# Visiting order of the node chunks in the plan and the merge, the merge's store counts, and the start-up of the node pass buffers

A Trainium2 kernel in raw Bass, reviewed for correctness before it was run.

## The reference

~~~python
import numpy as np
import jax
import jax.numpy as jnp
def _softmax(x, axis=-1):
    return jax.nn.softmax(x, axis=axis)
def _gelu(x):
    return jax.nn.gelu(x, approximate=True)
def _silu(x):
    return jax.nn.silu(x)
def _sigmoid(x):
    return jax.nn.sigmoid(x)
def _layernorm(x, axis=-1, eps=1e-05):
    m = jnp.mean(x, axis=axis, keepdims=True)
    v = jnp.var(x, axis=axis, keepdims=True)
    return (x - m) / jnp.sqrt(v + eps)
def _scatter_add(tgt, idx, src, axis=0):
    return tgt.at[idx].add(src)
def _segment_sum(src, seg, n):
    return jax.ops.segment_sum(src, seg, n)
kernel_name = 'mk_gnn_preln_d4_gnn_r32_5ce2f7'
def setup_inputs(seed: int=0):
    np.random.seed(seed)
    _w = jnp.asarray
    def _rec_inputs():
        import jax
        import jax.numpy as jnp
        _gk = jax.random.key(seed)
        x = -0.0006008 + 1.001 * jax.random.normal(jax.random.fold_in(_gk, 1), (50000, 256), jnp.float32)
        src = jax.random.randint(jax.random.fold_in(_gk, 2), (50000,), 0, 50000, jnp.int32)
        dst = jnp.minimum((50000 * jax.random.uniform(jax.random.fold_in(_gk, 3), (50000,)) ** 2.0).astype(jnp.int32), 49999)
        _o = jnp.argsort(dst, stable=True)
        src = src[_o]
        dst = dst[_o]
        edge_attr_2 = jax.random.uniform(jax.random.fold_in(_gk, 12), (50000, 2), jnp.float32, 0.0, 1)
        edge_weight = jax.random.uniform(jax.random.fold_in(_gk, 14), (50000,), jnp.float32, 0.0, 1)
        return (x, src, dst, edge_attr_2, edge_weight)
    x, src, dst, edge_attr_2, edge_weight = _rec_inputs()
    def _L0_gnn_setup():
        import jax, jax.numpy as jnp
        import numpy as np
        N_NODES = 10000
        N_EDGES = 10000
        D_IN = 256
        D_OUT = 256
        MAX_NORM = 0.95
        def _expmap0(u):
            un = jnp.linalg.norm(u, axis=-1, keepdims=True)
            un_c = jnp.maximum(un, 1e-15)
            return jnp.tanh(un_c) * u / un_c
        key = jax.random.key(seed)
        ks = jax.random.split(key, 7)
        x = jax.random.normal(ks[0], (N_NODES, D_IN), dtype=jnp.float32)
        edge_index = jax.random.randint(ks[1], (2, N_EDGES), 0, N_NODES, dtype=jnp.int64)
        W = jax.random.normal(ks[2], (D_OUT, D_IN), dtype=jnp.float32) * (1.0 / np.sqrt(D_IN))
        b = jax.random.normal(ks[3], (D_OUT,), dtype=jnp.float32) * 0.02
        mag_w = jax.random.normal(ks[4], (1, D_IN), dtype=jnp.float32) * 0.02
        mag_b = jax.random.normal(ks[5], (1,), dtype=jnp.float32) * 0.02
        attn_w = jax.random.normal(ks[6], (1, 2 * D_OUT), dtype=jnp.float32) * (1.0 / np.sqrt(2 * D_OUT))
        return {'x': x, 'edge_index': edge_index, 'W': W, 'b': b, 'mag_w': mag_w, 'mag_b': mag_b, 'attn_w': attn_w}
    _L0_gnn_all = _L0_gnn_setup()
    _L0_gnn_in = {k: v for k, v in _L0_gnn_all.items() if k in ('W', 'b', 'mag_w', 'mag_b', 'attn_w')}
    del _L0_gnn_all
    def _L1_gnn_setup():
        import jax, jax.numpy as jnp
        import numpy as np
        N_NODES = 3125
        N_EDGES = 100000
        D_IN = 256
        D_OUT = 256
        key = jax.random.key(seed)
        k1, k2, k3, k4, k5, k6 = jax.random.split(key, 6)
        x = jax.random.normal(k1, (N_NODES, D_IN), dtype=jnp.float32)
        edge_src = jax.random.randint(k2, (N_EDGES,), 0, N_NODES, dtype=jnp.int64)
        edge_dst = jax.random.randint(k3, (N_EDGES,), 0, N_NODES, dtype=jnp.int64)
        adj_vals = jax.random.uniform(k4, (N_EDGES,), dtype=jnp.float32)
        bound = 2.0 * np.sqrt(6.0 / (D_IN + D_OUT))
        w_nbr = jax.random.uniform(k5, (D_IN, D_OUT), dtype=jnp.float32, minval=-bound, maxval=bound)
        w_own = jax.random.uniform(k6, (D_IN, D_OUT), dtype=jnp.float32, minval=-bound, maxval=bound)
        bias = jnp.zeros((D_OUT,), dtype=jnp.float32)
        return {'x': x, 'edge_src': edge_src, 'edge_dst': edge_dst, 'adj_vals': adj_vals, 'w_nbr': w_nbr, 'w_own': w_own, 'bias': bias}
    _L1_gnn_all = _L1_gnn_setup()
    _L1_gnn_in = {k: v for k, v in _L1_gnn_all.items() if k in ('w_nbr', 'w_own', 'bias')}
    del _L1_gnn_all
    def _L2_gnn_setup():
        import jax, jax.numpy as jnp
        import numpy as np
        N_NODES = 10000
        N_EDGES = 10000
        D_IN = 256
        D_OUT = 256
        NEG_SLOPE = 0.2
        key = jax.random.key(seed)
        ks = jax.random.split(key, 8)
        feature = jax.random.normal(ks[0], (N_NODES, D_IN), dtype=jnp.float32)
        src = jax.random.randint(ks[1], (N_EDGES,), 0, N_NODES, dtype=jnp.int32)
        dst = jax.random.randint(ks[2], (N_EDGES,), 0, N_NODES, dtype=jnp.int32)
        s = 1.0 / np.sqrt(D_IN)
        W_s = jax.random.normal(ks[3], (D_OUT, D_IN), dtype=jnp.float32) * s
        W_t = jax.random.normal(ks[4], (D_OUT, D_IN), dtype=jnp.float32) * s
        W_attn = jax.random.normal(ks[5], (1, D_OUT), dtype=jnp.float32) * (1.0 / np.sqrt(D_OUT))
        W_fc = jax.random.normal(ks[6], (D_OUT, D_IN), dtype=jnp.float32) * s
        b_fc = jnp.zeros((D_OUT,), dtype=jnp.float32)
        return {'feature': feature, 'src': src, 'dst': dst, 'W_s': W_s, 'W_t': W_t, 'W_attn': W_attn, 'W_fc': W_fc, 'b_fc': b_fc}
    _L2_gnn_all = _L2_gnn_setup()
    _L2_gnn_in = {k: v for k, v in _L2_gnn_all.items() if k in ('W_s', 'W_t', 'W_attn', 'W_fc', 'b_fc')}
    del _L2_gnn_all
    def _L3_gnn_setup():
        import jax, jax.numpy as jnp
        import numpy as np
        N_NODES = 3125
        N_EDGES = 50000
        IN_FEATS = 256
        OUT_FEATS = 64
        NUM_HEADS = 4
        key = jax.random.key(seed)
        k_h, k_adj, k_dir, k_wf, k_wr, k_af = jax.random.split(key, 6)
        h = jax.random.normal(k_h, (N_NODES, IN_FEATS), dtype=jnp.float32)
        adj = jax.random.randint(k_adj, (2, N_EDGES), 0, N_NODES, dtype=jnp.int64)
        bit = jax.random.randint(k_dir, (N_EDGES,), 0, 2).astype(jnp.float32)
        direction = jnp.stack([bit, 1.0 - bit], axis=1)
        s_w = float(np.sqrt(6.0 / (IN_FEATS + OUT_FEATS)))
        s_a = float(np.sqrt(6.0 / (NUM_HEADS + OUT_FEATS)))
        W_forward = jax.random.uniform(k_wf, (OUT_FEATS, IN_FEATS), jnp.float32, -s_w, s_w)
        W_reverse = jax.random.uniform(k_wr, (OUT_FEATS, IN_FEATS), jnp.float32, -s_w, s_w)
        attn_forward = jax.random.uniform(k_af, (1, NUM_HEADS, OUT_FEATS), jnp.float32, -s_a, s_a)
        return {'h': h, 'adj': adj, 'direction': direction, 'W_forward': W_forward, 'W_reverse': W_reverse, 'attn_forward': attn_forward}
    _L3_gnn_all = _L3_gnn_setup()
    _L3_gnn_in = {k: v for k, v in _L3_gnn_all.items() if k in ('W_forward', 'W_reverse', 'attn_forward')}
    del _L3_gnn_all
    return {'x': x, 'src': src, 'dst': dst, 'edge_attr_2': edge_attr_2, 'edge_weight': edge_weight, 'L0_gnn_W': _L0_gnn_in['W'], 'L0_gnn_b': _L0_gnn_in['b'], 'L0_gnn_mag_w': _L0_gnn_in['mag_w'], 'L0_gnn_mag_b': _L0_gnn_in['mag_b'], 'L0_gnn_attn_w': _L0_gnn_in['attn_w'], 'L1_gnn_w_nbr': _L1_gnn_in['w_nbr'], 'L1_gnn_w_own': _L1_gnn_in['w_own'], 'L1_gnn_bias': _L1_gnn_in['bias'], 'L2_gnn_W_s': _L2_gnn_in['W_s'], 'L2_gnn_W_t': _L2_gnn_in['W_t'], 'L2_gnn_W_attn': _L2_gnn_in['W_attn'], 'L2_gnn_W_fc': _L2_gnn_in['W_fc'], 'L2_gnn_b_fc': _L2_gnn_in['b_fc'], 'L3_gnn_W_forward': _L3_gnn_in['W_forward'], 'L3_gnn_W_reverse': _L3_gnn_in['W_reverse'], 'L3_gnn_attn_forward': _L3_gnn_in['attn_forward']}
def reference(x, src, dst, edge_attr_2, edge_weight, L0_gnn_W, L0_gnn_b, L0_gnn_mag_w, L0_gnn_mag_b, L0_gnn_attn_w, L1_gnn_w_nbr, L1_gnn_w_own, L1_gnn_bias, L2_gnn_W_s, L2_gnn_W_t, L2_gnn_W_attn, L2_gnn_W_fc, L2_gnn_b_fc, L3_gnn_W_forward, L3_gnn_W_reverse, L3_gnn_attn_forward):
    import jax
    import jax.numpy as jnp
    def _L0_gnn_ref(x, edge_index, W, b, mag_w, mag_b, attn_w):
        import jax, jax.numpy as jnp
        import numpy as np
        N_NODES = 10000
        N_EDGES = 10000
        D_IN = 256
        D_OUT = 256
        MAX_NORM = 0.95
        def _expmap0(u):
            un = jnp.linalg.norm(u, axis=-1, keepdims=True)
            un_c = jnp.maximum(un, 1e-15)
            return jnp.tanh(un_c) * u / un_c
        N = x.shape[0]
        F_out = W.shape[0]
        h_raw = x @ W.T + b
        h_dir = h_raw / jnp.maximum(jnp.linalg.norm(h_raw, axis=-1, keepdims=True), 1e-12)
        h_mag = jax.nn.sigmoid(x @ mag_w.T + mag_b) * 1.5
        h = h_dir * h_mag
        src, tgt = (edge_index[0], edge_index[1])
        h_src = h[src]
        h_tgt = h[tgt]
        a_s, a_t = (attn_w[0, :F_out], attn_w[0, F_out:])
        scores = h_src @ a_s + h_tgt @ a_t
        mx = jnp.maximum(jax.ops.segment_max(scores, tgt, num_segments=N), -1000000000.0)
        ex = jnp.exp(scores - mx[tgt])
        se = jax.ops.segment_sum(ex, tgt, num_segments=N)
        attn_weights = ex / (se[tgt] + 1e-10)
        agg = jax.ops.segment_sum(h_src * attn_weights[:, None], tgt, num_segments=N)
        h_combined = h + agg
        h_poincare = _expmap0(h_combined)
        norms = jnp.linalg.norm(h_poincare, axis=1, keepdims=True)
        return jnp.where(norms > MAX_NORM, h_poincare * (MAX_NORM / (norms + 1e-08)), h_poincare)
    def _L1_gnn_ref(x, edge_src, edge_dst, adj_vals, w_nbr, w_own, bias):
        import jax, jax.numpy as jnp
        import numpy as np
        N_NODES = 3125
        N_EDGES = 100000
        D_IN = 256
        D_OUT = 256
        h = x @ w_nbr
        msgs = adj_vals[:, None] * h[edge_src]
        agg = jax.ops.segment_sum(msgs, edge_dst, num_segments=x.shape[0])
        return agg + x @ w_own + bias
    def _L2_gnn_ref(feature, src, dst, W_s, W_t, W_attn, W_fc, b_fc):
        import jax, jax.numpy as jnp
        import numpy as np
        N_NODES = 10000
        N_EDGES = 10000
        D_IN = 256
        D_OUT = 256
        NEG_SLOPE = 0.2
        n = feature.shape[0]
        proj_s = feature @ W_s.T
        proj_t = feature @ W_t.T
        z = proj_s[src] + proj_t[dst]
        z = jnp.where(z >= 0, z, NEG_SLOPE * z)
        e = (z @ W_attn.T)[:, 0]
        m = jax.ops.segment_max(e, src, num_segments=n)
        m = jnp.where(jnp.isfinite(m), m, 0.0)
        e_exp = jnp.exp(e - m[src])
        denom = jax.ops.segment_sum(e_exp, src, num_segments=n)
        alpha = e_exp / denom[src]
        msg = feature[src] * alpha[:, None]
        agg = jax.ops.segment_sum(msg, dst, num_segments=n)
        return agg @ W_fc.T + b_fc
    def _L3_gnn_ref(h, adj, direction, W_forward, W_reverse, attn_forward):
        import jax, jax.numpy as jnp
        import numpy as np
        N_NODES = 3125
        N_EDGES = 50000
        IN_FEATS = 256
        OUT_FEATS = 64
        NUM_HEADS = 4
        N = h.shape[0]
        H = attn_forward.shape[1]
        h_fwd = h @ W_forward.T
        h_rev = h @ W_reverse.T
        src, dst = (adj[0], adj[1])
        messages = h_fwd[src] * direction[:, 0:1] + h_rev[src] * direction[:, 1:2]
        scores = jnp.einsum('ef,hf->eh', messages, attn_forward[0])
        scores = jax.nn.leaky_relu(scores, negative_slope=0.2)
        exp_scores = jnp.exp(scores - scores.max(axis=0, keepdims=True))
        sum_exp = jax.ops.segment_sum(exp_scores, dst, num_segments=N)
        norm = exp_scores / (sum_exp[dst] + 1e-10)
        outs = [jax.ops.segment_sum(messages * norm[:, hd:hd + 1], dst, num_segments=N) for hd in range(H)]
        out = jnp.stack(outs, axis=1)
        return out.reshape(N, -1)
    edge_index = jnp.stack([src, dst])
    h = jnp.maximum(_layernorm(x, axis=-1), 0.0)
    x = x + _L0_gnn_ref(h, edge_index, L0_gnn_W, L0_gnn_b, L0_gnn_mag_w, L0_gnn_mag_b, L0_gnn_attn_w)
    h = jnp.maximum(_layernorm(x, axis=-1), 0.0)
    x = x + _L1_gnn_ref(h, src, dst, edge_weight, L1_gnn_w_nbr, L1_gnn_w_own, L1_gnn_bias)
    h = jnp.maximum(_layernorm(x, axis=-1), 0.0)
    x = x + _L2_gnn_ref(h, src, dst, L2_gnn_W_s, L2_gnn_W_t, L2_gnn_W_attn, L2_gnn_W_fc, L2_gnn_b_fc)
    h = jnp.maximum(_layernorm(x, axis=-1), 0.0)
    x = x + _L3_gnn_ref(h, edge_index, edge_attr_2, L3_gnn_W_forward, L3_gnn_W_reverse, L3_gnn_attn_forward)
    return x
_drawn_inputs = setup_inputs
def setup_inputs(seed=0):
    import zlib
    import numpy as np
    out = dict(_drawn_inputs(seed))
    spreads = {'L1_gnn_bias': (0.0, 0.1), 'L2_gnn_b_fc': (0.0, 0.1)}
    factors = {'L0_gnn_b': 44.899, 'L0_gnn_mag_w': 85.48, 'L0_gnn_attn_w': 200.0, 'L2_gnn_W_s': 63.496}
    for name, (base, spread) in spreads.items():
        noise = np.random.default_rng([zlib.crc32(name.encode()), seed]).standard_normal(out[name].shape)
        drawn = base * np.exp(spread * noise) if base else spread * noise
        out[name] = jnp.asarray(drawn.astype(out[name].dtype))
    for name, factor in factors.items():
        out[name] = (out[name] * factor).astype(out[name].dtype)
    return out
~~~

## The kernel before

This version passed the check below.

Parts that the change does not touch are left out, as marked.

~~~python
from contextlib import ExitStack
import concourse.bass as bass
from concourse import mybir
ALU = mybir.AluOpType
ACT = mybir.ActivationFunctionType
AX = mybir.AxisListType
F32 = mybir.dt.float32
BF16 = mybir.dt.bfloat16
F16 = mybir.dt.float16
I32 = mybir.dt.int32
P = 128
U = 8
R = 16
BANKS = 8
D = 256
FAR = 1e30
class Phase:
    def __init__(self, nc, name):
        self.nc, self.name, self.sems, self.ctx = nc, name, [], ExitStack()
    def sb(self, name, shape, dt=F32):
        return self.ctx.enter_context(self.nc.sbuf_tensor(f"{self.name}_{name}", shape, dt))
    def ps(self, name, shape, dt=F32):
        return self.ctx.enter_context(self.nc.psum_tensor(f"{self.name}_{name}", shape, dt))
    def sem(self, name):
        self.sems.append(self.nc.alloc_semaphore(f"{self.name}_{name}"))
# ... lines 26 to 69 left out
def load_edges(nc, k, a, rows):
    ph = Phase(nc, "load")
    E, TC, B = k.E, k.TC, k.TC // P
# ... lines 73 to 98 left out
    with nc.Block() as block:
        @block.gpsimd
        def _(pool):
            nc.gpsimd.iota(prev_i[:], pattern=[[P * P, B]], base=-1, channel_multiplier=P).then_inc(preset, 1)
            for t in raw_i:
                nc.gpsimd.iota(t[:], pattern=[[P * P, B], [1, P]], base=0, channel_multiplier=P).then_inc(preset, 1)
        @block.sync
        def _(sp):
            sp.wait_ge(preset, 5)
            for at_rows, b, cols, at, n, w in runs():
                for field, t in ((a["src"], raw_i[0]), (a["dst"], raw_i[1]), (a["edge_weight"], raw[2])):
# ... lines 110 to 123 left out
        def _(dve):
            nc.vector.memset(raw[2][:], 0.0).then_inc(preset, 1)
            nc.vector.memset(pair[:], 0.0).then_inc(preset, 1)
            dve.wait_ge(landed, n_landed)
            for n in range(2):
# ... lines 129 to 156 left out
def rank_phase(nc, k, name, key, payload, width, target, only_if):
    ph = Phase(nc, name)
    NI, NT, NTH = k.NT // U, k.NT, k.NT
# ... lines 160 to 324 left out
def rank_sources(nc, k, pos_out, ends, table_src, score, rows_out):
    ph = Phase(nc, "rank_src")
    NT, NTH, BLOCKS, FOUR, TWO = k.NT, k.NT, k.NT // U, 4, 2 * U
    LATE = 15 * U
    START, GATHERED, B = NT - LATE, BLOCKS - LATE // U, k.TC // P
# ... lines 330 to 383 left out
    with nc.Block() as block:
# ... lines 385 to 546 left out
        def _(pool):
# ... lines 548 to 558 left out
            def keep(i):
# ... lines 560 to 562 left out
                nc.gpsimd.tensor_copy(late_src[:, m:m + U], of_src[:, half * U:half * U + U, D]).then_inc(late_kept, 1)
            def block_of(i, half, uses, late, stored_uses):
                at = half * U
                pool.wait_ge(indexed, 2 * (i + 1))
                pool.sem_inc(turn_pool, 1)
                if late is not None:
                    pool.wait_ge(scored, i)
                    pool.sem_inc(turn_pool, 1)
# ... lines 571 to 573 left out
                for j in range(at, at + U):
                    nc.gpsimd.indirect_dma_start(of_src[:, j, :], None, table_src,
                                                 bass.IndirectOffsetOnAxis(take_src[:, j:j + 1], 0)).then_inc(src_got[half], 16)
                if late is not None:
                    join(i - 1, 1 - half, late)
                index(i + 1, 1 - half)
                for j in range(at, at + U):
# ... lines 581 to 609 left out
def segments(nc, k, name, keys, rows, width, same_prev, same_next, whole, field=0):
    ph = Phase(nc, name)
    B = whole.shape[1]
    fields = keys.shape[1]
    got = ph.sb("got", [P, B, width, fields])
    key = got[:, :, :, field]
    prev, nxt = ph.sb("prev", [P, B]), ph.sb("next", [P, B])
    preset, landed, s_done = ph.sem("preset"), ph.sem("landed"), ph.sem("done")
    table = keys.rearrange("(r w) c -> r w c", w=width)
    n_dma = 0
# ... lines 620 to 622 left out
    with nc.Block() as block:
        @block.sync
        def _(sp):
            sp.wait_ge(preset, 3)
            for b in range(B):
                r, n = b * P, min(P, rows - b * P)
# ... lines 629 to 639 left out
        def _(dve):
            nc.vector.memset(got[:], -5.0).then_inc(preset, 1)
            nc.vector.memset(prev[:], -1.0).then_inc(preset, 1)
            nc.vector.memset(nxt[:], -2.0).then_inc(preset, 1)
            dve.wait_ge(landed, 16 * n_dma)
            last = width - 1
# ... lines 646 to 652 left out
def segment_reduce(nc, k, name, val, same_prev, same_next, whole, op, out):
    ph = Phase(nc, name)
    H, B, W = (1 if len(val.shape) == 3 else val.shape[1]), whole.shape[1], val.shape[-1]
# ... lines 656 to 662 left out
    ends = ph.sb("ends", [P, 6, B, H])
    total = ph.sb("total", [H, 2, B * P])
    go_rows = ph.sb("go_rows", [H, 2, B * P])
    carry_row = ph.sb("carry_row", [H, 2, B * P])
    carry = ph.sb("carry", [P, 2, B, H])
    p_rows = [ph.ps(f"rows{n}", [P, 512]) for n in range(6)]
    p_carry = ph.ps("p_carry", [P, 512])
    step_done, preset, go_ends, val_ends, carried, rows_in = (ph.sem(n) for n in (
        "step", "preset", "go_ends", "val_ends", "carried", "rows_in"))
    F, L, n = slice(0, W), W - 1, B * P
    def flat(t):
        return t.rearrange("p b w -> p (b w)")
    def values(t, h):
        return t[:] if len(t.shape) == 3 else t[:, h]
    def across(column):
        return column.rearrange("p (b o) -> p b o", o=1).to_broadcast([P, B, H])
    with nc.Block() as block:
        @block.gpsimd
        def _(pool):
            nc.gpsimd.memset(head_f[:], none).then_inc(preset, 1)
            nc.gpsimd.memset(head_b[:], none).then_inc(preset, 1)
            nc.gpsimd.memset(carry_row[:], none).then_inc(preset, 1)
            pool.wait_ge(preset, 3)
            nc.gpsimd.memset(head_f[:, :, 0:1], one).then_inc(preset, 1)
            nc.gpsimd.memset(head_b[:, :, L:W], one).then_inc(preset, 1)
        @block.vector
        def _(dve):
# ... lines 690 to 708 left out
            dve.sem_inc(val_ends, 1)
            dve.wait_ge(preset, 5)
            chain(nc.vector.tensor_tensor_scan(flat(lead_f[:]), flat(go_f[:]), flat(head_f[:]), none, step, join))
            chain(nc.vector.tensor_tensor_scan(flat(lead_b[:])[:, ::-1], flat(go_b[:])[:, ::-1], flat(head_b[:])[:, ::-1],
# ... lines 713 to 717 left out
            dve.wait_ge(rows_in, 2)
            chain(nc.vector.tensor_tensor_scan(total[:, 0, :], go_rows[:, 0, :], p_rows[0][0:H, 0:n], none, step, join))
            chain(nc.vector.tensor_tensor_scan(total[:, 1, ::-1], go_rows[:, 1, ::-1], p_rows[3][0:H, 0:n][:, ::-1],
                                               none, step, join))
            chain(nc.vector.tensor_tensor(carry_row[:, 0, 1:n], p_rows[2][0:H, 1:n], total[:, 0, 0:n - 1], step))
            chain(nc.vector.tensor_tensor(carry_row[:, 1, 0:n - 1], p_rows[5][0:H, 0:n - 1], total[:, 1, 1:n], step))
            dve.sem_inc(carried, 1)
            dve.wait_ge(rows_in, 3)
# ... lines 726 to 759 left out
def sorted_edges(nc, k, sorted_rows, dst_keys, src_row):
    ph = Phase(nc, "sorted")
    B, NT = k.TC // P, k.NT
    got = ph.sb("got", [P, B, P, 5])
    field = [{0: src_row, 1: k.dst_row, 2: k.weight_row}[n] if n in (0, 1, 2) else ph.sb(f"field{n}", [P, B, P]) for n in range(5)]
    turned = [ph.ps(f"turned{n}", [P, B * P]) for n in range(5)]
    preset, landed, split, turn, s_done, kept = (ph.sem(n) for n in ("preset", "landed", "split", "turn", "done", "kept"))
    with nc.Block() as block:
        @block.sync
        def _(sp):
            sp.wait_ge(preset, 1)
            for b in range(B):
                n = min(P, NT - b * P)
# ... lines 773 to 781 left out
        def _(dve):
            nc.vector.memset(got[:], 0.0).then_inc(preset, 1)
            dve.wait_ge(landed, 16 * B)
            for n in range(5):
# ... lines 786 to 794 left out
                    ins = nc.tensor.transpose(turned[n][:, b * P:(b + 1) * P], field[n][:, b, :], k.ident[:])
                ins.then_inc(turn, 1)
    ph.close()
def edge_columns(nc, k):
    ph = Phase(nc, "columns")
    step = ph.sem("step")
    with nc.Block() as block:
        @block.vector
        def _(dve):
            chain = Chain(dve, step)
            chain(nc.vector.tensor_copy(k.src_i[:], k.fields[:, :, 0]))
            chain(nc.vector.tensor_copy(k.dst_i[:], k.fields[:, :, 1]))
    ph.close()
G = 4
ROWS = G * P
CHUNKS = 14
CT = 28
def chunk_at(q):
    return q // 2 if q % 2 == 0 else CHUNKS - 1 - q // 2
class Steps(Chain):
    def __init__(self, engine, sem, turn, each):
        self.engine, self.sem, self.base, self.n, self.each = engine, sem, turn * each, 0, each
    def __call__(self, instruction):
        self.n += 1
        assert self.n <= self.each
        instruction.then_inc(self.sem, 1)
        self.engine.wait_ge(self.sem, self.base + self.n)
    def end(self):
        assert self.n == self.each, (self.n, self.each)
def group_rows(table, base, n=ROWS):
    return table[bass.ds(base, n), :].rearrange("(p g) f -> p g f", g=G)
def spread(column, n):
    return column.rearrange("p (g o) -> p g o", o=1).to_broadcast([P, G, n])
GATHER_LAG = 2
S = 4
class Group:
    def __init__(self, H, side, uses, groups):
# ... lines 832 to 839 left out
def pipeline(engine, groups, stages, apart=0, by_tile=False):
# ... lines 841 to 843 left out
    def step(i, c):
        live = []
        for lag, stage in stages:
            side = (c - lag) % S
            uses = i + (c - lag - side) // S
            H = uses * S + side
# ... lines 850 to 867 left out
def plan(nc, k, dst_row, src_row, tables):
    ph = Phase(nc, "plan")
    NT, B, K, V = k.NT, k.TC // P, k.K, k.V
    HALF = (K + 1) // 2
    SB = -(-K // P)
# ... lines 873 to 877 left out
    last_col, left = ph.sb("last_col", [P, B]), ph.sb("left", [P, NT])
    begin, until, length, upto, zeros = (ph.sb(n, [P, CHUNKS]) for n in ("begin", "until", "length", "upto", "zeros"))
    moved = ph.sb("moved", [P, 3, CHUNKS])
    turn_in, turned = ph.sb("turn_in", [P, 5, CHUNKS]), ph.sb("turned", [CHUNKS, 5, P])
    back, edge_back = ph.sb("back", [P, CHUNKS]), ph.sb("edge_back", [P, CHUNKS])
    hot_step, hot_edge = ph.sb("hot_step", [CHUNKS, 2 * HALF]), ph.sb("hot_edge", [CHUNKS, V])
    at_step, node = ph.sb("at_step", [P, 2 * HALF]), ph.sb("node", [P, 2 * HALF])
    node_place, edge_place = ph.sb("node_place", [1, 2 * HALF]), ph.sb("edge_place", [1, 2 * HALF])
# ... lines 886 to 901 left out
    with nc.Block() as block:
        @block.gpsimd
        def _(pool):
            nc.gpsimd.iota(wide_i[:], pattern=[[1, 2 * HALF]], base=0, channel_multiplier=0).then_inc(counted, 1)
            nc.gpsimd.iota(tile_i[:], pattern=[[P, B]], base=0, channel_multiplier=1).then_inc(counted, 1)
            nc.gpsimd.memset(zeros[:], 0.0).then_inc(counted, 1)
            for q in range(CHUNKS):
                c = chunk_at(q)
                nc.gpsimd.memset(moved[:, 1, q:q + 1], float(CT * (q - c))).then_inc(counted, 1)
# ... lines 911 to 920 left out
        def _(dve):
            chain = Chain(dve, step)
            dve.wait_ge(counted, 3 + 3 * CHUNKS)
            chain(nc.vector.tensor_copy(wide[:], wide_i[:]))
            chain(nc.vector.tensor_copy(tile[:], tile_i[:]))
            chain(nc.vector.tensor_copy(high_i[:], dst_row[:, :, P - 1]))
            chain(nc.vector.tensor_scalar(high_i[:], high_i[:], 7, None, ALU.logical_shift_right))
            chain(nc.vector.tensor_copy(high[:], high_i[:]))
            chain(nc.vector.tensor_scalar(last_col[:], tile[:], float(NT), FAR, ALU.is_ge, ALU.mult))
            chain(nc.vector.tensor_tensor(high[:], high[:], last_col[:], ALU.add))
            for b in range(B):
                ins = nc.vector.tensor_scalar(passed[b][:], wide[:, 0:k.TC], high[:, b:b + 1], None, ALU.is_ge)
            chain(ins)
            dve.sem_inc(passed_n, 1)
            dve.wait_ge(rowed, 1)
            chain(nc.vector.tensor_scalar(last_col[:], p_col[:, 0:B], float(NT - 1), None, ALU.min))
            chain(nc.vector.tensor_tensor(last_col[:], last_col[:], tile[:], ALU.add))
            chain(nc.vector.tensor_scalar(left[:], p_row[:, 0:NT], float(NT - 1), 1.0, ALU.min, ALU.add))
            chain(nc.vector.tensor_tensor(left[:], left[:], wide[:, 0:NT], ALU.add))
            chain(nc.vector.memset(begin[:, 0:1], 0.0))
            half = CHUNKS // 2
            last_of = left[:].rearrange("p (c t) -> p c t", t=CT)[:, :, CT - 1]
            nc.vector.tensor_copy(until[:, 0::2], last_of[:, 0:half])
            nc.vector.tensor_copy(until[:, 1::2], last_of[:, half:CHUNKS][:, ::-1])
            nc.vector.tensor_copy(begin[:, 2::2], last_of[:, 0:half - 1])
            chain(nc.vector.tensor_copy(begin[:, 1::2], last_of[:, half - 1:CHUNKS - 1][:, ::-1]))
            chain(nc.vector.tensor_tensor(length[:], until[:], begin[:], ALU.subtract))
            chain(nc.vector.tensor_tensor_scan(upto[:], length[:], zeros[:], 0.0, ALU.add, ALU.add))
            chain(nc.vector.tensor_tensor(turn_in[:, 0, :], upto[:], length[:], ALU.subtract))
            chain(nc.vector.tensor_tensor(moved[:, 0, :], begin[:], turn_in[:, 0, :], ALU.subtract))
            chain(nc.vector.tensor_tensor(turn_in[:, 1, :], turn_in[:, 0, :], back[:], ALU.subtract))
            chain(nc.vector.tensor_tensor(moved[:, 2, :], moved[:, 0, :], edge_back[:], ALU.add))
            nc.vector.tensor_copy(turn_in[:, 2:5, 0:1], moved[:, :, 0:1])
            chain(nc.vector.tensor_tensor(turn_in[:, 2:5, 1:CHUNKS], moved[:, :, 1:CHUNKS], moved[:, :, 0:CHUNKS - 1], ALU.subtract))
            dve.sem_inc(to_turn, 1)
            for q in range(CHUNKS):
                at = CT * chunk_at(q)
                fours = CT // G
                ins = nc.vector.tensor_scalar(flush_at[:, fours * q:fours * (q + 1)], left[0:1, at + G - 1:at + CT:G],
                                              moved[0:1, 0, q:q + 1], None, ALU.subtract)
            dve.wait_ge(turned_n, 1)
            chain(nc.vector.tensor_copy(turned[:, 0:2, :].rearrange("c n p -> c (n p)"), p_row[0:CHUNKS, 0:2 * P]))
            chain(nc.vector.tensor_copy(turned[:, 2:5, :].rearrange("c n p -> c (n p)"), p_col[0:CHUNKS, 0:3 * P]))
            nc.vector.tensor_scalar(hot_step[:], wide[0:CHUNKS, :], turned[:, 0, 0:1], None, ALU.is_ge)
            chain(nc.vector.tensor_scalar(hot_edge[:], wide[0:CHUNKS, 0:V], turned[:, 1, 0:1], None, ALU.is_ge))
            dve.sem_inc(hot_n, 1)
            dve.wait_ge(shifted, 1)
# ... lines 968 to 1027 left out
        def _(pe):
# ... lines 1029 to 1037 left out
            for n in range(5):
                to = p_row[0:CHUNKS, n * P:(n + 1) * P] if n < 2 else p_col[0:CHUNKS, (n - 2) * P:(n - 1) * P]
                ins = nc.tensor.transpose(to, turn_in[:, n, :], k.ident[:])
            ins.then_inc(turned_n, 1)
# ... lines 1042 to 1050 left out
            for n, h in enumerate(halves):
                nc.tensor.matmul(p_step[n][:, 0:HALF], turned[:, 3, :], hot_step[:, h], start=True, stop=True)
                ins = nc.tensor.matmul((p_row, p_col)[n][:, 0:HALF], k.ones[0:CHUNKS, :], hot_step[:, h], start=True, stop=True)
            ins.then_inc(placed, 1)
            pe.wait_ge(edge_hot, 1)
# ... lines 1056 to 1073 left out
def by_step(nc, k, name, rows, out):
    ph = Phase(nc, name)
    B, HALF = k.TC // P, (k.K + 1) // 2
# ... lines 1077 to 1103 left out
def merge(nc, k, name, base, out, table=None, weight=None, heads=None, ordered=None):
    ph = Phase(nc, name)
    NT, K, V, LAG = k.NT, k.K, k.V, 4
    HELD, TOTAL = (2, 2) if heads is not None else (14, 7)
# ... lines 1108 to 1114 left out
    held = [ph.sb(f"held{h}", [P, G, D]) for h in range(HELD)]
    total = [ph.sb(f"total{h}", [P, G, D]) for h in range(TOTAL)]
    banks = ph.ps("banks", [P, BANKS * 512])
    planned, opened, seeded, masked, clear, steps, kept, rows_ready, indexed, turn_pool, turn_sp = (ph.sem(n) for n in (
        "planned", "opened", "seeded", "masked", "clear", "steps", "kept", "rows_ready", "indexed", "turn_pool", "turn_sp"))
    held_got, put = ph.sem_per_slot("held_got", HELD), ph.sem_per_slot("put", TOTAL)
    row_in = ph.sem_per_slot("row_in", R // LAG) if heads is None else None
    small = "the plan makes its entries from masked tile numbers, so they lie in the ring and in the banks"
# ... lines 1123 to 1146 left out
    with nc.Block() as block:
# ... lines 1148 to 1204 left out
                    pe.wait_ge(clear, s + 1)
                    nc.tensor.matmul(banks[:, bass.ds(nc.s_assert_within(
                        at[2 * j + 1], 0, (BANKS - 1) * 512, skip_runtime_bounds_check_because=small), D)], mask[j][:], rows[:, bass.ds(at[2 * j], D)],
                                     start=False, stop=False, skip_group_check=True).then_inc(steps, 1)
            in_steps(pe, go)
        @block.scalar
        def _(act):
            TURN = 2 * CT // G
            class At:
                def __init__(self, i, w):
                    self.i, self.w = i + w // TURN, w % TURN
                    self.fixed = isinstance(i, int)
                    self.end = self.fixed and self.i >= groups // TURN
                    self.held, self.total, self.side = self.w % HELD, self.w % TOTAL, self.w % 2
                    self.held_uses = self.i * (TURN // HELD) + self.w // HELD
                    self.total_uses = self.i * (TURN // TOTAL) + self.w // TOTAL
                def group(self):
                    per = TURN // 2
                    return self.i * per + self.w if self.w < per else groups - per + (self.w - per) - self.i * per
                def later(self, n):
                    return At(self.i, self.w + n)
                def stored(self, uses):
                    late = out.shape[0] % P > 0 and self.total == (TURN - 1) % TOTAL and not (self.fixed and self.i == 0)
                    return 16 * (uses + 1) if late else 16 * uses
            def hold(q):
                if base.shape[1] == G * D:
                    act.dma_start(held[q.held][:].rearrange("p g f -> p (g f)"), turned_group(base, q.group())
                                  ).then_inc(held_got[q.held], 16)
                else:
                    act.dma_start(held[q.held][:], tile_rows(base, q.group() * ROWS)).then_inc(held_got[q.held], 16)
            def four_banks(q):
                first = q.side * G
                return banks[:, first * 512:(first + G) * 512].rearrange("p (n f) -> p n f", n=G)[:, :, 0:D]
            def seed(q):
                act.wait_ge(held_got[q.held], 16 * (q.held_uses + 1))
                nc.scalar.copy(four_banks(q), held[q.held][:]).then_inc(seeded, G)
            at = []
            def flush(q):
                H = q.i * TURN + q.w
                if q.w % 4 == 0:
                    at[:] = counts(act, flush_at, H, min(4, TURN - q.w))
                ahead = q.later(2)
                act.wait_ge(steps, at[q.w % 4])
                if not (q.fixed and q.total_uses == 0):
                    act.wait_ge(put[q.total], q.stored(q.total_uses))
                nc.scalar.copy(total[q.total][:], four_banks(q)).then_inc(kept, G)
                act.wait_ge(kept, H * G + G)
                if not ahead.end:
                    seed(ahead)
                rows_out = ROWS
                if out.shape[0] == k.N and q.fixed:
                    rows_out = max(0, min(ROWS, k.N - q.group() * ROWS))
                whole, part = rows_out // P, rows_out % P
                if out.shape[1] == G * D:
                    act.dma_start(turned_group(out, q.group()), total[q.total][:].rearrange("p g f -> p (g f)")
                                  ).then_inc(put[q.total], 16)
                elif whole:
                    act.dma_start(tile_rows(out, q.group() * ROWS, whole), total[q.total][:, 0:whole, :]).then_inc(put[q.total], 16)
                if part:
                    begin = q.group() * ROWS + whole * P
                    act.dma_start(out[begin:begin + part, :], total[q.total][0:part, whole, :]).then_inc(put[q.total], 16)
                coming = q.later(2 + HELD)
                if not coming.end:
# ... lines 1268 to 1272 left out
            for n in range(2):
                seed(At(0, n))
            for n in range(2, HELD):
                hold(At(0, n))
            act.wait_ge(seeded, 2 * G)
            for n in range(2):
                hold(At(0, HELD + n))
            act.wait_ge(planned, 16 * len(k.plan))
            turns = groups // TURN
            def turn(i):
                for w in range(TURN):
                    flush(At(i, w))
            turn(0)
            with act.Fori(1, turns - 2) as i:
                turn(i)
            turn(turns - 2)
            turn(turns - 1)
            for h in range(TOTAL):
                extra = out.shape[0] % P > 0 and h == (TURN - 1) % TOTAL
                act.wait_ge(put[h], 16 * (groups // TOTAL + extra))
        @block.gpsimd
        def _(pool):
            def index(t, slot):
                nc.gpsimd.tensor_copy(take_i[:, slot:slot + LAG], columns(k.src_v, t, LAG)).then_inc(indexed, 1)
            if table is not None:
                index(0, 0)
            pool.wait_ge(planned, 16 * len(k.plan))
            if ordered is not None:
                release(pool, turn_pool)
                return
            def block(c, i, j, first):
                t = i * R + j
                if table is not None:
                    index(t + LAG, (j + LAG) % R)
                if not first:
                    pool.wait_ge(steps, counts(pool, free_at, t + LAG - 1 - R, 1)[0])
                    pool.sem_inc(turn_pool, 1)
# ... lines 1310 to 1344 left out
def shares_by_edge(nc, k, shares, table, out):
    ph = Phase(nc, "share_in")
    NI, HALF, RING = k.NT // U, U // 2, 4
    TURNED = NI * 4 // 7
    GATHERED = NI - TURNED
    START = GATHERED * U
# ... lines 1351 to 1381 left out
    with nc.Block() as block:
        @block.gpsimd
        def _(pool):
            def index(i, half):
                nc.gpsimd.tensor_copy(take_i[:, half, :], columns(k.pos_i, i * U, U)).then_inc(indexed, 1)
            def keep(i, half, uses):
                pool.wait_ge(got_in[half], 16 * U * uses)
                pool.sem_inc(turn_pool, 1)
                nc.gpsimd.tensor_copy(columns(out, i * U, U), got[:, half, :]).then_inc(copied, 1)
            def gathers(i, half, late):
                pool.wait_ge(indexed, i + 1)
                pool.sem_inc(turn_pool, 1)
                if late is not None:
                    pool.wait_ge(copied, i)
                    pool.sem_inc(turn_pool, 1)
                for j in range(U):
                    if j == HALF:
                        if late is not None:
                            keep(i - 1, 1 - half, late)
                        index(i + 1, 1 - half)
                    nc.gpsimd.indirect_dma_start(got[:, half, j:j + 1], None, shares,
# ... lines 1403 to 1460 left out
def node_pass(nc, k, layer, x_in, mixed_in=None, tables=()):
# ... lines 1462 to 1465 left out
    banks = 4
    def both(name, shape):
        return [ph.sb(f"{name}{h}", shape) for h in range(S)]
    x = both("x", [P, G, D])
    if layer == 1:
# ... lines 1471 to 1490 left out
    if layer == 0:
        size2, gate, size2m, inv_size, scale = (both(n, [P, G]) for n in ("size2", "gate", "size2m", "inv_size", "scale"))
        rows_h, pair_h = both("rows_h", [P, G, D + 2]), both("pair_h", [P, G, 2])
    preset, averaging = ph.sem("preset"), ph.sem("averaging")
    x_got, mixed_got, t_put = (ph.sem_per_slot(n, S) for n in ("x_got", "mixed_got", "t_put"))
    joined, squared, tanhed, pooling, rooted = (ph.sem(n) for n in ("joined", "squared", "tanhed", "pooling", "rooted"))
# ... lines 1497 to 1508 left out
    with nc.Block() as block:
        @block.sync
        def _(sp):
# ... lines 1512 to 1515 left out
            def load_x(q):
                base, rows = q.H * ROWS, ROWS
                if x_in.shape[0] == k.N and isinstance(base, int):
                    rows = min(ROWS, k.N - base)
                    if rows <= 0:
# ... lines 1521 to 1525 left out
                elif layer == 1:
                    whole, part = rows // P, rows % P
                    sp.dma_start(x[q.h][:, 0:whole, :], tile_rows(x_in, base, whole)).then_inc(x_got[q.h], 16)
                    if part:
                        begin = base + whole * P
                        sp.dma_start(x[q.h][0:part, whole, :], x_in[begin:begin + part, :]).then_inc(x_got[q.h], 16)
                else:
                    sp.dma_start(x[q.h][0:rows // G], group_rows(x_in, base, rows)).then_inc(x_got[q.h], 16)
            def store_tables(q):
# ... lines 1535 to 1541 left out
                    sp.sem_inc(turn_sp, 1)
                    sp.wait_ge(raw_made, G * (q.H + 1))
                    parts = [out[q.h][:, 0], own[q.h][:]]
                elif layer == 2:
                    sp.wait_ge(out_made, G * (q.H + 1))
                    sp.sem_inc(turn_sp, 1)
                    sp.wait_ge(bias_in, q.H + 1)
                    parts = [out[q.h][:, :, 0:2, :].rearrange("p g n f -> p g (n f)"), out[q.h][:, :, 2, :], biased[q.h][:]]
                else:
                    sp.wait_ge(out_made, G * (q.H + 1))
                    parts = [out[q.h][:, 0]]
                for table, part in zip(tables, parts):
                    if table.shape[1] == G * D:
                        sp.dma_start(turned_group(table, q.H), part.rearrange("p g f -> p (g f)")).then_inc(t_put[q.h], 16)
                    elif layer == 0:
                        sp.dma_start(group_rows(table, q.H * ROWS), part).then_inc(t_put[q.h], 16)
                    else:
                        sp.dma_start(tile_rows(table, q.H * ROWS), part).then_inc(t_put[q.h], 16)
            sp.wait_ge(preset, S)
            pipeline(sp, groups, ([(0, load)] if layer == 1 else []) + [(0, load_x), (store_lag, store_tables)], apart=2)
            for h in range(S):
                sp.wait_ge(t_put[h], 16 * n_put * uses_of(h, groups))
        @block.vector
        def _(dve):
            for h in range(S):
                nc.vector.memset(x[h][:], 0.0).then_inc(preset, 1)
            nc.vector.memset(minus_half[:], -0.5).then_inc(preset, 1)
            if layer == 1:
                nc.vector.memset(half[:], 0.5).then_inc(preset, 1)
            def clamp(q):
                s = small[q.h]
                dve.wait_ge(rooted, q.H + 1)
                if not q.new:
                    dve.wait_ge(tanhed, q.last)
                    dve.wait_ge(joined, q.last)
                nc.vector.tensor_scalar(s[3][:], s[4][:], 1e-15, None, ALU.max).then_inc(clamped, 1)
                dve.wait_ge(clamped, q.H + 1)
                nc.vector.reciprocal(s[5][:], s[3][:]).then_inc(inverted, 1)
            def ball(q):
                s = small[q.h]
                dve.wait_ge(inverted, q.H + 1)
                dve.wait_ge(tanhed, q.H + 1)
                steps = Steps(dve, pooling, q.H, 7)
                steps(nc.vector.tensor_tensor(s[7][:], s[6][:], s[5][:], ALU.mult))
# ... lines 1586 to 1628 left out
            def average_tile(q, g):
                if g == 0:
                    dve.wait_ge(x_got[q.h], 16 * (q.i + 1) + (16 if layer == 1 and q.final and x_in.shape[0] % P else 0))
                    if not q.new:
                        dve.wait_ge(normed, q.last)
# ... lines 1634 to 1709 left out
        def _(pool):
# ... lines 1711 to 1730 left out
                if not q.new:
                    pool.wait_ge(joined, q.last)
                nc.gpsimd.tensor_tensor(s[4][:], s[2][:], half[:], ALU.pow).then_inc(rooted, 1)
            def size(q):
                pool.wait_ge(gated, q.H + 1)
                steps = Steps(pool, pooling, q.H, 3)
                def scalar(*operands):
                    pool.sem_inc(turn_pool, 1)
                    return nc.gpsimd.tensor_scalar(*operands)
                steps(scalar(size2m[q.h][:], size2[q.h][:], 1e-24, None, ALU.max))
                steps(nc.gpsimd.tensor_tensor(inv_size[q.h][:], size2m[q.h][:], minus_half[:], ALU.pow))
                steps(nc.gpsimd.tensor_tensor(size2m[q.h][:], inv_size[q.h][:], gate[q.h][:], ALU.mult))
                steps.end()
                if not q.new:
                    pool.wait_ge(out_made, q.last)
                    pool.sem_inc(turn_pool, 1)
                    pool.wait_ge(paired, q.last)
                scalar(scale[q.h][:], size2m[q.h][:], 1.5, None, ALU.mult).then_inc(scale_made, 1)
            pool.wait_ge(preset, S + (2 if layer == 1 else 1))
            pipeline(pool, groups, {
                0: [(0, deviation), (after_lag, size)],
                1: [(join_lag, deviation), (0, root)],
                2: [(0, deviation), (0, keys)],
            }.get(layer, [(0, deviation)]))
            if layer == 2:
                for h in range(S):
                    pool.wait_ge(key_put[h], 16 * G * uses_of(h, groups))
        @block.tensor
        def _(pe):
            def turn(q, g):
                t = G * q.H + g
                if layer <= 1 and g < G - 1:
                    pe.wait_ge(normed_tile, (G - 1) * q.H + g + 1)
                else:
                    pe.wait_ge(normed, q.H + 1)
                if not (q.first and g < 2):
                    pe.wait_ge(rectified, t - 1)
# ... lines 1768 to 1870 left out
def score_sources(nc, k, table_src, table_dst, out, h_out):
    ph = Phase(nc, "score2")
    NT, LAG, HOT = k.NT, 4, 4
# ... lines 1874 to 1885 left out
    RING = 4
# ... lines 1887 to 1905 left out
    with nc.Block() as block:
# ... lines 1907 to 2020 left out
        def _(act):
            BEHIND = 3
# ... lines 2023 to 2069 left out
def score_messages(nc, k, table, messages, out):
    ph = Phase(nc, "score3")
    NT, LAG, W = k.NT, 4, 68
# ... lines 2073 to 2144 left out
def powers(nc, k, name, rows, most, power):
# ... lines 2146 to 2156 left out
    ph.close()
def divide(nc, k, name, power, total, share):
    ph = Phase(nc, name)
    below, inverse = ph.sb("below", [P, k.TC // P, P]), ph.sb("inverse", [P, k.TC // P, P])
    step = ph.sem("step")
    with nc.Block() as block:
        @block.vector
        def _(dve):
            chain = Chain(dve, step)
            chain(nc.vector.tensor_scalar(below[:], total[:], 1e-10, None, ALU.add))
            chain(nc.vector.reciprocal(inverse[:], below[:]))
            chain(nc.vector.tensor_tensor(share[:], power[:], inverse[:], ALU.mult))
    ph.close()
def shares_by_source(nc, k, cols, shares, table):
    hold = Phase(nc, "by_src")
    B, NT = k.TC // P, k.NT
    same_prev, same_next, whole = hold.sb("same_prev", [P, B, P]), hold.sb("same_next", [P, B, P]), hold.sb("whole", [P, B])
    score, most, power, total, share = (hold.sb(n, [P, B, P]) for n in ("score", "most", "power", "total", "share"))
    inverse = hold.sb("inverse", [P, B, P])
    segments(nc, k, "src_seg", k.src_sorted, NT, P, same_prev, same_next, whole)
    to_rows(nc, k, "src_rows", cols, score)
    segment_reduce(nc, k, "src_max", score, same_prev, same_next, whole, "max", most)
    powers(nc, k, "src_exp", score, most, power)
    segment_reduce(nc, k, "src_sum", power, same_prev, same_next, whole, "sum", total)
    ph = Phase(nc, "src_out")
    step, stored, turned, s_done = (ph.sem(n) for n in ("step", "stored", "turned", "done"))
    p = ph.ps("p", [P, k.TC])
    with nc.Block() as block:
        @block.vector
        def _(dve):
            chain = Chain(dve, step)
            chain(nc.vector.reciprocal(inverse[:], total[:]))
            chain(nc.vector.tensor_tensor(share[:], power[:], inverse[:], ALU.mult))
            dve.wait_ge(turned, 1)
# ... lines 2191 to 2207 left out
def head_powers(nc, k, scores):
    ph = Phase(nc, "head_pow")
    NT = k.NT
# ... lines 2211 to 2238 left out
def head_shares(nc, k, powers):
    hold = Phase(nc, "heads")
    B, NT = k.TC // P, k.NT
    all_rows, all_total = hold.sb("rows", [P, 4, B, P]), hold.sb("total", [P, 4, B, P])
    rows, total = [all_rows[:, n] for n in range(4)], [all_total[:, n] for n in range(4)]
    ph = Phase(nc, "head_rows")
    cols = [ph.sb(f"cols{n}", [P, k.TC]) for n in range(4)]
# ... lines 2246 to 2270 left out
    with nc.Block() as block:
        @block.vector
        def _(dve):
            chain = Chain(dve, step)
            for n in range(4):
                chain(nc.vector.tensor_scalar(below[n][:], total[n], 1e-10, None, ALU.add))
                chain(nc.vector.reciprocal(inverse[n][:], below[n][:]))
                nc.vector.tensor_tensor(share[n][:], rows[n], inverse[n][:], ALU.mult).then_inc(shared, 1)
# ... lines 2279 to 2363 left out
def gnn_kernel(nc, a, out, check=None):
# ... lines 2365 to 2369 left out
    B = k.TC // P
    assert k.N == k.E and k.N % G == 0
    def dram(name, shape):
        return nc.dram_tensor(name, shape, F32).ap()
    with ExitStack() as ctx:
        def sb(name, shape, dt=F32):
            return ctx.enter_context(nc.sbuf_tensor(name, shape, dt))
# ... lines 2377 to 2391 left out
        def early(name, shape, dt=F32):
            return until_heads.enter_context(nc.sbuf_tensor(name, shape, dt))
# ... lines 2394 to 2401 left out
        k.plan = [nc.dram_tensor(n, (1, w), I32).ap() for n, w in
# ... lines 2403 to 2474 left out
_INS = ["x", "src", "dst", "edge_attr_2", "edge_weight", "L0_gnn_W", "L0_gnn_b", "L0_gnn_mag_w", "L0_gnn_mag_b",
        "L0_gnn_attn_w", "L1_gnn_w_nbr", "L1_gnn_w_own", "L1_gnn_bias", "L2_gnn_W_s", "L2_gnn_W_t", "L2_gnn_W_attn",
        "L2_gnn_W_fc", "L2_gnn_b_fc", "L3_gnn_W_forward", "L3_gnn_W_reverse", "L3_gnn_attn_forward"]
def kernel(**inputs):
# ... lines 2479 to 2483 left out
    for name in _INS:
        array = np.ascontiguousarray(inputs[name])
        arrays[f"in_{name}"] = array
        aps[name] = nc.dram_tensor(f"in_{name}", array.shape, mybir.dt.from_np(array.dtype), kind="ExternalInput").ap()
    out = nc.dram_tensor("out_0", arrays["in_x"].shape, F32, kind="ExternalOutput").ap()
# ... lines 2489 to 2492 left out
~~~

## The change

The merge alternates between chunks from the two ends of the node range. This version starts each pair at the high end, so chunk 13 comes first, then 0, 12, 1 and so on. The plan's `begin`/`until` columns, the merge's `group()` and the accounting for the short last group, which now falls in the first half of turn 0, follow the new order. The node pass also drops the zero fill of its `x` slots and the waits on it, since every slot is filled by a whole group before the short group reaches it.

~~~diff
--- before.py
+++ after.py
@@ -809,9 +809,9 @@
 ROWS = G * P
 CHUNKS = 14
 CT = 28
 def chunk_at(q):
-    return q // 2 if q % 2 == 0 else CHUNKS - 1 - q // 2
+    return CHUNKS - 1 - q // 2 if q % 2 == 0 else q // 2
 class Steps(Chain):
     def __init__(self, engine, sem, turn, each):
         self.engine, self.sem, self.base, self.n, self.each = engine, sem, turn * each, 0, each
     def __call__(self, instruction):
@@ -936,15 +936,15 @@
             chain(nc.vector.tensor_scalar(last_col[:], p_col[:, 0:B], float(NT - 1), None, ALU.min))
             chain(nc.vector.tensor_tensor(last_col[:], last_col[:], tile[:], ALU.add))
             chain(nc.vector.tensor_scalar(left[:], p_row[:, 0:NT], float(NT - 1), 1.0, ALU.min, ALU.add))
             chain(nc.vector.tensor_tensor(left[:], left[:], wide[:, 0:NT], ALU.add))
-            chain(nc.vector.memset(begin[:, 0:1], 0.0))
+            chain(nc.vector.memset(begin[:, 1:2], 0.0))
             half = CHUNKS // 2
             last_of = left[:].rearrange("p (c t) -> p c t", t=CT)[:, :, CT - 1]
-            nc.vector.tensor_copy(until[:, 0::2], last_of[:, 0:half])
-            nc.vector.tensor_copy(until[:, 1::2], last_of[:, half:CHUNKS][:, ::-1])
-            nc.vector.tensor_copy(begin[:, 2::2], last_of[:, 0:half - 1])
-            chain(nc.vector.tensor_copy(begin[:, 1::2], last_of[:, half - 1:CHUNKS - 1][:, ::-1]))
+            nc.vector.tensor_copy(until[:, 1::2], last_of[:, 0:half])
+            nc.vector.tensor_copy(until[:, 0::2], last_of[:, half:CHUNKS][:, ::-1])
+            nc.vector.tensor_copy(begin[:, 3::2], last_of[:, 0:half - 1])
+            chain(nc.vector.tensor_copy(begin[:, 0::2], last_of[:, half - 1:CHUNKS - 1][:, ::-1]))
             chain(nc.vector.tensor_tensor(length[:], until[:], begin[:], ALU.subtract))
             chain(nc.vector.tensor_tensor_scan(upto[:], length[:], zeros[:], 0.0, ALU.add, ALU.add))
             chain(nc.vector.tensor_tensor(turn_in[:, 0, :], upto[:], length[:], ALU.subtract))
             chain(nc.vector.tensor_tensor(moved[:, 0, :], begin[:], turn_in[:, 0, :], ALU.subtract))
@@ -1219,13 +1219,13 @@
                     self.held_uses = self.i * (TURN // HELD) + self.w // HELD
                     self.total_uses = self.i * (TURN // TOTAL) + self.w // TOTAL
                 def group(self):
                     per = TURN // 2
-                    return self.i * per + self.w if self.w < per else groups - per + (self.w - per) - self.i * per
+                    return groups - per + self.w - self.i * per if self.w < per else self.i * per + (self.w - per)
                 def later(self, n):
                     return At(self.i, self.w + n)
                 def stored(self, uses):
-                    late = out.shape[0] % P > 0 and self.total == (TURN - 1) % TOTAL and not (self.fixed and self.i == 0)
+                    late = out.shape[0] % P > 0 and self.total == (TURN // 2 - 1) % TOTAL
                     return 16 * (uses + 1) if late else 16 * uses
             def hold(q):
                 if base.shape[1] == G * D:
                     act.dma_start(held[q.held][:].rearrange("p g f -> p (g f)"), turned_group(base, q.group())
@@ -1287,9 +1287,9 @@
                 turn(i)
             turn(turns - 2)
             turn(turns - 1)
             for h in range(TOTAL):
-                extra = out.shape[0] % P > 0 and h == (TURN - 1) % TOTAL
+                extra = out.shape[0] % P > 0 and h == (TURN // 2 - 1) % TOTAL
                 act.wait_ge(put[h], 16 * (groups // TOTAL + extra))
         @block.gpsimd
         def _(pool):
             def index(t, slot):
@@ -1556,16 +1556,13 @@
                     elif layer == 0:
                         sp.dma_start(group_rows(table, q.H * ROWS), part).then_inc(t_put[q.h], 16)
                     else:
                         sp.dma_start(tile_rows(table, q.H * ROWS), part).then_inc(t_put[q.h], 16)
-            sp.wait_ge(preset, S)
             pipeline(sp, groups, ([(0, load)] if layer == 1 else []) + [(0, load_x), (store_lag, store_tables)], apart=2)
             for h in range(S):
                 sp.wait_ge(t_put[h], 16 * n_put * uses_of(h, groups))
         @block.vector
         def _(dve):
-            for h in range(S):
-                nc.vector.memset(x[h][:], 0.0).then_inc(preset, 1)
             nc.vector.memset(minus_half[:], -0.5).then_inc(preset, 1)
             if layer == 1:
                 nc.vector.memset(half[:], 0.5).then_inc(preset, 1)
             def clamp(q):
@@ -1745,9 +1742,9 @@
                     pool.wait_ge(out_made, q.last)
                     pool.sem_inc(turn_pool, 1)
                     pool.wait_ge(paired, q.last)
                 scalar(scale[q.h][:], size2m[q.h][:], 1.5, None, ALU.mult).then_inc(scale_made, 1)
-            pool.wait_ge(preset, S + (2 if layer == 1 else 1))
+            pool.wait_ge(preset, 2 if layer == 1 else 1)
             pipeline(pool, groups, {
                 0: [(0, deviation), (after_lag, size)],
                 1: [(join_lag, deviation), (0, root)],
                 2: [(0, deviation), (0, keys)],
~~~

## The check

The check is the build for the chip, then a run in the instruction-level simulator with its race detector on. The run must end, and the outputs must be finite and agree with the reference within bounds. The ways it can end:

A. it passes
B. a data race: two accesses to the same memory (SBUF, PSUM or DRAM) that nothing orders, a PSUM bank conflict among them
C. a semaphore race: a wait that different increments can meet, or an increment or clear that is not ordered with a wait and can change what the wait sees
D. deadlock or hang: instructions wait on each other for ever, whether the build finds the cycle, the simulator stops, or the run times out
E. NaN or inf turns up in an output or on the way
F. wrong values: finite, but they differ from the reference by more than the check allows
G. a read of memory that was never written or still holds another tile's data, or an access out of bounds
H. the build refuses the kernel: no space, an operand or instruction that the hardware rules do not allow, or a check of the builder such as low-precision accumulation
I. the chip stops the program with an error

## The review, before the run

Sizes: N = 50000, NT = 14·28 = 392 tiles, 98 groups of 512 rows. Group 97 has 336 rows, so `whole = 2` and `part = 80`. An N-row output therefore takes two stores for that group.

**Plan order: safe.** `chunk_at` now gives 13, 0, 12, 1, …, 7, 6.
- `until[:, 1::2]` takes chunks 0..6 and `until[:, 0::2]` takes 13..7.
- `begin[:, 1:2]` is 0 for chunk 0. `begin[:, 3::2]` takes the ends of chunks 0..5, and `begin[:, 0::2]` the ends of 12..6. All 14 columns are written and the counts match.
- `moved` at q = 0 is no longer zero. It is still applied, because `turn_in[:, 2:5, 0:1]` copies it and `hot_step` row 0 compares against 0, so it is all ones.
- `flush_at` and the tile shift both use `chunk_at`. The left-out `back` and `edge_back` fills sit in or near the same loop, and `edge_back` presumably uses its `c`.

**Merge group order: safe.** `group()` gives 91..97 for i = 0, w = 0..6, then 0..6. This matches `flush_at`. Group 97 is in `turn(0)`, where `q.fixed` holds, so `rows_out` is 336 as it should be.

**Node pass: safe as far as shown.**
- Groups 0..3 fill all four `x` slots completely. Group 97 uses slot 1, which then holds finite rows of group 93. The old version had the same stale rows there, so the memset was not what protected them.
- `preset` now gets 1 increment, or 2 in layer 1, and the pool waits for exactly that. A `preset` wait in left-out code would be a residual risk.

**Merge store counts: least trust.** `put[total]` is raised only by stores that the scalar engine issues itself, 16 per DMA (the Trainium skill's "DMA: Bandwidth & Descriptors" says a completed DMA adds the full 16). Before reusing a `total` slot, the same engine executes `act.wait_ge(put[q.total], q.stored(q.total_uses))`. The new `stored` adds 16 on every use of slot `(TURN // 2 - 1) % TOTAL`, and the exemption for `self.i == 0` is gone.

With TOTAL = 7 this works. The slot is 6. Its first use is w = 6, where the guard skips the wait and group 97 adds 32. Its next use is w = 13, with uses = 1 and a wait for 32. That is met.

With heads, `HELD, TOTAL = (2, 2)`. The slot is 6 % 2 = 0, used at w = 0, 2, 4, 6, and group 97 is only its fourth use:
- w = 0: uses 0, no wait. Group 91 is whole, so one store is issued and `put[0]` reaches 16.
- w = 2: uses 1, `late` is true, and the wait is for 16·(1+1) = 32. `put[0]` can only reach 16.
- The extra 16 would come from w = 6, which the same in-order engine issues after this wait.

The scalar engine stops there for good. It no longer seeds banks or flushes, so the other engines stop behind it.

The old code was right for both values of TOTAL. The short group was w = 13, the last of turn 0, so no use in turn 0 needed the extra and every later use of that slot did.

This matters only if the heads merge writes an output whose row count is not a multiple of 128. The call is left out. However, the four-head layer is the reference's last, the kernel's `out` has 50000 rows, and `merge` has a branch for `out.shape[0] == k.N`. So the heads merge almost surely writes the final output.

The final drain, `groups // TOTAL + extra`, would be right: 49 + 1 stores on slot 0. Only the waits inside turn 0 ask too early.

A correct test would count the extra only for uses after the short group: in turn 0, only when w > TURN // 2 - 1.

Chances: A 8%, B 2%, C 2%, D 82%, E 1%, F 3%, G 1%, H 1%, I 0%.

Forecast: D

## The result

The version deadlocked.

~~~text
DeadlockException: Deadlock detected!
simulate(): machine quiescent with 5 timeline(s) still parked — deadlock:
  core 0 I-27805: parked on SemWait { wait: SyncWait { sync_type: semaphore, id: 102, ant_name: Some("merge3_seeded"), wait_mode: sem_ge_reg, wait_value: None, wait_reg: Some("SP_tmp_27802") }, receive_overhead_ns: 0 }
  core 0 I-28409: parked on SemWait { wait: SyncWait { sync_type: semaphore, id: 113, ant_name: Some("merge3_put0"), wait_mode: sem_ge_imm, wait_value: Some(32), wait_reg: None }, receive_overhead_ns: 4 }
  core 0 I-29913: parked on SemWait { wait: SyncWait { sync_type: semaphore, id: 105, ant_name: Some("merge3_steps"), wait_mode: sem_ge_reg, wait_value: None, wait_reg: Some("Pool_tmp_29910") }, receive_overhead_ns: 8 }
  core 0 I-30982: parked on SemWait { wait: SyncWait { sync_type: semaphore, id: 105, ant_name: Some("merge3_steps"), wait_mode: sem_ge_reg, wait_value: None, wait_reg: Some("DVE_tmp_27882") }, receive_overhead_ns: 11 }
  core 0 I-31000: parked on SemWait { wait: SyncWait { sync_type: semaphore, id: 104, ant_name: Some("merge3_clear"), wait_mode: sem_ge_reg, wait_value: None, wait_reg: Some("PE_tmp_28152") }, receive_overhead_ns: 12 }
  Core 0: ACT waits for an instruction of its own.
  The program has branches, so an instruction said to be still to come may never run.
  Core 0: ACT is stuck at I-28409 (EventSemaphore, just before kernel.py:1250): merge3_put0 (Sem113) is 16 and must be >= 32. ACT I-28414 (DMACopy, kernel.py:1262) would add 16, but comes 4 instructions after this wait, on the same engine; 27 more instructions would add to it.
  Core 0: SP is stuck at I-27805 (EventSemaphore): merge3_seeded (Sem102) is 16 and must be >= 19. ACT I-28413 (TensorCopy, kernel.py:1240) would add 4, but comes 3 instructions after I-28409, where ACT is stuck; 51 more instructions would add to it.
  Core 0: PE is stuck at I-31000 (FusedRegOps, just before kernel.py:1206): merge3_clear (Sem104) is 24 and must be >= 25. SP I-27789 (EventSemaphore) adds 4 on each pass of its loop, and SP is stuck in that loop at I-27805; 7 more instructions would add to it.
  Core 0: PL is stuck at I-29913 (EventSemaphore, just before kernel.py:1130): merge3_steps (Sem105) is 24 and must be >= 35. PE I-28164 (Matmult, kernel.py:1206) adds 1 on each pass of its loop, and PE is stuck in that loop at I-31000; 14 more instructions would add to it.
[cut]
~~~

## The repair

A later version passed the same check. Against the failing version:

~~~diff
--- before.py
+++ after.py
@@ -1218,19 +1218,19 @@
                     self.held, self.total, self.side = self.w % HELD, self.w % TOTAL, self.w % 2
                     self.held_uses = self.i * (TURN // HELD) + self.w // HELD
                     self.total_uses = self.i * (TURN // TOTAL) + self.w // TOTAL
                 def group(self):
                     per = TURN // 2
                     return groups - per + self.w - self.i * per if self.w < per else self.i * per + (self.w - per)
                 def later(self, n):
                     return At(self.i, self.w + n)
                 def stored(self, uses):
-                    late = out.shape[0] % P > 0 and self.total == (TURN // 2 - 1) % TOTAL
+                    late = out.shape[0] % P > 0 and self.total == (TURN // 2 - 1) % TOTAL and not (self.fixed and self.i == 0 and self.w < TURN // 2)
                     return 16 * (uses + 1) if late else 16 * uses
             def hold(q):
                 if base.shape[1] == G * D:
                     act.dma_start(held[q.held][:].rearrange("p g f -> p (g f)"), turned_group(base, q.group())
                                   ).then_inc(held_got[q.held], 16)
                 else:
                     act.dma_start(held[q.held][:], tile_rows(base, q.group() * ROWS)).then_inc(held_got[q.held], 16)
             def four_banks(q):
                 first = q.side * G
~~~

## Why

**The lines.** In the merge, `TURN` is 2·28 // 4 = 14, so `(TURN // 2 - 1) % TOTAL` is 6 % `TOTAL`. The new `stored` is

`late = out.shape[0] % P > 0 and self.total == (TURN // 2 - 1) % TOTAL`

and, when `late` holds, it returns `16 * (uses + 1)`. The added 16 stands for the second store of the short group, the one under `if part:`. Without the old exemption for `self.i == 0`, the extra is demanded at every wait on that slot, including waits that come before the short group.

**The count, with `TOTAL` = 2.** The slot is 0, used in turn 0 at w = 0, 2, 4, 6 and so on. Group 97 stands at w = 6.

- w = 0: `total_uses` is 0, the wait is skipped, and one store brings `put0` to 16.
- w = 2: `total_uses` is 1, so the wait asks for 32, while `put0` can only be 16.

**Waiter and holder in code order.** In `flush` for w = 2, `act.wait_ge(put[q.total], q.stored(q.total_uses))` comes first. That trip's own store comes after it on the same engine. The extra store of w = 6 comes later still. So ACT waits for increments that only its own later instructions can make.

The tool says the same: `merge3_put0 (Sem113) is 16 and must be >= 32`, and I-28414 `comes 4 instructions after this wait, on the same engine`. Two counts fix the place.

- `merge3_seeded` is 16, which is four seeds of 4: two at the start, then one each from w = 0 and w = 1. ACT therefore stopped in w = 2.
- Besides I-28414, the stores to slot 0 still to come in the code are w = 4, w = 6 twice, and w = 8, 10, 12, then seven each in the loop body and the last two turns. That is 27, the tool's `27 more instructions`, and it includes the second store of group 97.

The other stalls follow. SP wants a seed that ACT makes after its stuck wait, PE wants a `clear` from SP's loop, and Pool wants `steps` from PE. DVE also waits on `merge3_steps`; its explanation is cut off.

**Why the old line held.** The short group was w = 13, the last of turn 0. No use in turn 0 came after it, so exempting the whole turn was exact.

**The repair.** One line changes. It adds `and not (self.fixed and self.i == 0 and self.w < TURN // 2)`, so the extra is asked for only after group 97. Slot 0 then waits for 16, 32 and 48 at w = 2, 4 and 6. At w = 8 it waits for 16·5 = 80, and five stores have been issued by then. With `TOTAL` = 7 the slot is 6: w = 6 skips its wait, and w = 13 asks for 32 after two stores. Later turns count the extra every time, as they must.

This is a cure: the waits still cover every earlier store to the slot, and no more. The other changes (`chunk_at`, the `begin` and `until` columns, `group`, the final drain, the removed `x` memsets and `preset` waits) stand unchanged in the version that passed, so none of them caused the stop.

**Not settled.** The calls to `merge` are left out, so which earlier merges write an output whose row count is not a multiple of 128 cannot be read.

## On a chip

It would hang on a chip too: by the code, one engine's in-order stream waits for a count that only its own later stores raise. The Trainium skill's "Debugging Trainium Hangs" lists an unsatisfiable set of semaphore waits as a cause of kernel hangs. No chip run is shown.

## The review in hindsight

The review was right about the place and the letter. The deciding step was to work `stored` out for both values of `TOTAL` rather than only for 7, where it holds. With `HELD, TOTAL = (2, 2)` it wrote that at w = 2 "the wait is for 16·(1+1) = 32. `put[0]` can only reach 16", and the tool printed those two numbers.

It also placed the extra store correctly, in w = 6 on the same in-order engine (the store that the tool names first, I-28414, is w = 2's own), and saw why the old exemption of turn 0 had been exact. The condition it proposed, `w > TURN // 2 - 1` in turn 0, is the repair's condition.

One link stayed an inference, because the call is left out: that the heads merge writes an output of 50000 rows. The review said so, and supported it with the `out.shape[0] == k.N` branch and the four-head layer being the last. The tool's `merge3` and its count of 27 remaining stores now confirm it.

The remaining 18% went to other letters. No real flaw shows.

## What to carry to other kernels

When an irregular item moves to another place in a loop, recount every wait that allows for its extra increment, separately for uses before it and after it. An exemption that covers a whole turn is exact only if the item's slot is not used again in that turn. Do the count for every ring depth the function can take: here, by the count, depth 7 is satisfied, and depth 2 stopped on the slot's second use.
